# A change to a kernel

A Trainium2 kernel in raw Bass. Each change is traced through the code before it is run; then its result is given, and at the end why.

## The inputs

From the reference program:

~~~python
kernel_name = 'mk_conv_seq_d1_conv_nchw512_015edc'
_drawn_inputs = setup_inputs
def setup_inputs(seed: int = 0):
    np.random.seed(seed)
    _w = jnp.asarray
    def _rec_inputs():
        import jax
        import jax.numpy as jnp
        _gk = jax.random.key(seed)
        x = -9.26e-05 + 0.9999 * jax.random.normal(jax.random.fold_in(_gk, 1), (8, 512, 96, 96), jnp.float32)
        return x
    x = _rec_inputs()
    def _L0_conv_setup():
        import jax, jax.numpy as jnp
        import numpy as np
        N, C, H, W = (8, 512, 96, 96)
        CQK = C // 8
        NEG = -1e+30
        key = jax.random.key(seed)
        ks = jax.random.split(key, 8)
        s = 0.02
        return {'x': jax.random.normal(ks[0], (N, C, H, W), dtype=jnp.float32), 'wq': jax.random.normal(ks[1], (CQK, C), dtype=jnp.float32) * s, 'bq': jax.random.normal(ks[2], (CQK,), dtype=jnp.float32) * s, 'wk': jax.random.normal(ks[3], (CQK, C), dtype=jnp.float32) * s, 'bk': jax.random.normal(ks[4], (CQK,), dtype=jnp.float32) * s, 'wv': jax.random.normal(ks[5], (C, C), dtype=jnp.float32) * s, 'bv': jax.random.normal(ks[6], (C,), dtype=jnp.float32) * s, 'gamma': jnp.float32(0.5)}
    _L0_conv_all = _L0_conv_setup()
    _L0_conv_in = {k: v for k, v in _L0_conv_all.items() if k in ('wq', 'bq', 'wk', 'bk', 'wv', 'bv', 'gamma', )}
    del _L0_conv_all
    return {
        "x": x,
        "L0_conv_wq": _L0_conv_in["wq"],
        "L0_conv_bq": _L0_conv_in["bq"],
        "L0_conv_wk": _L0_conv_in["wk"],
        "L0_conv_bk": _L0_conv_in["bk"],
        "L0_conv_wv": _L0_conv_in["wv"],
        "L0_conv_bv": _L0_conv_in["bv"],
        "L0_conv_gamma": _L0_conv_in["gamma"],
    }
def setup_inputs(seed=0):
    import zlib
    import numpy as np
    out = dict(_drawn_inputs(seed))
    spreads = {}
    factors = {'L0_conv_bq': 8.0, 'L0_conv_bk': 8.0, 'L0_conv_bv': 5.513}
    for name, (base, spread) in spreads.items():
        noise = np.random.default_rng([zlib.crc32(name.encode()), seed]).standard_normal(out[name].shape)
        drawn = base * np.exp(spread * noise) if base else spread * noise
        out[name] = jnp.asarray(drawn.astype(out[name].dtype))
    for name, factor in factors.items():
        out[name] = (out[name] * factor).astype(out[name].dtype)
    return out
~~~

## The kernel

This version passes the check below. Parts that the changes do not touch are left out, as marked.

~~~python
from contextlib import ExitStack
import concourse.bass as bass
from concourse import mybir
F32 = mybir.dt.float32
F32R = mybir.dt.float32r
F16 = mybir.dt.float16
BF16 = mybir.dt.bfloat16
U32 = mybir.dt.uint32
ALU = mybir.AluOpType
ACT = mybir.ActivationFunctionType
AX = mybir.AxisListType
P = 128
N, C, H, W = 8, 512, 96, 96
CQ = C // 8
S = 96
CH = C // P
L = 4
BL = L * S
NB = S // L
PX = H * W
XR = 4
CP = XR * 4
NP = P // CP
PS = NB // NP
KEPT = 2
POOL_CH = 2
SPILT = CH - KEPT
NEG = -1e30
P_SCALE = 4096.0
X_SCALE = 4096.0
TINY = 2.0 ** -100
EXPONENT = 0x7F800000
def walk(eng, step, tail):
    for t in range(XR):
        step(t, t)
    with eng.Fori(1, NB // XR) as j:
        for u in range(XR):
            step(j * XR + u, XR + u)
    for t in range(NB, NB + tail):
        step(t, t)
def loop(eng, step, unroll):
    with eng.Fori(0, NB // unroll) as j:
        for u in range(unroll):
            step(j * unroll + u, u, j)
def inside(k):
    return 0 <= k < NB
def criss_cross(nc, x, wqkT, bqk, wvT, bv, gamma, out):
    ctx = ExitStack()
    with ctx:
        def sb(name, shape, dt):
            return ctx.enter_context(nc.sbuf_tensor(name, shape, dt))
        def sem(name):
            return ctx.enter_context(nc.semaphore(name))
        row_exp_dram = nc.dram_tensor("row_exp_dram", (S, NB, BL), F32, kind="Internal").ap()
        spill_dram = nc.dram_tensor("spill_dram", (SPILT, P, PX), F32, kind="Internal").ap()
        x_rows = x.rearrange("n (c p) (b l) w -> n b p c (l w)", p=P, l=L)
        out_rows = out.rearrange("n (c p) (b l) w -> n b p c (l w)", p=P, l=L)
        x_cols = x.rearrange("n (g c) y w -> n g y c w", c=CP)
        wv_hi = sb("wv_hi", [P, CH, C], F32R)
        wv_lo = sb("wv_lo", [P, CH, C], F32R)
        wqk_hi = sb("wqk_hi", [P, CH, P], F32R)
        wqk_lo = sb("wqk_lo", [P, CH, P], F32R)
        ident = sb("ident", [P, P], F32)
        ident_bf = sb("ident_bf", [S, S], BF16)
        neg_diag = sb("neg_diag", [S, L, S], BF16)
        bqk_sb = sb("bqk_sb", [P, 1], F32)
        gamma_sb = sb("gamma_sb", [P, 1], F32)
        bv_sb = sb("bv_sb", [P, CH], F32)
        gbv = sb("gbv", [P, CH], F32)
        x_ring = sb("x_ring", [P, XR, CH * BL], F32)
        x_amax = sb("x_amax", [P, NB], F32)
        scale_sb = sb("scale_sb", [P, 8], F32)
        amax1, amax_all, x_scale, x_unscale, power = (scale_sb[:, i:i + 1] for i in range(5))
        neg_max = sb("neg_max", [S, 2, L], F32)
        exp_sum = sb("exp_sum", [S, 2, L], F32)
        nmax = sb("nmax", [S, 2 * S], F32)
        esum = sb("esum", [S, 2 * S], F32)
        row_nmax, col_nmax = nmax[:, 0:S], nmax[:, S:2 * S]
        row_sum, col_sum = esum[:, 0:S], esum[:, S:2 * S]
        row_factor = sb("row_factor", [S, S], F32)
        col_factor = sb("col_factor", [S, S], F32)
        weight = sb("weight", [S, 2, BL], F32)
        kept = sb("kept", [P, KEPT, PX], F32)
        qk_all = kept[:, 0, :]
        col_exp = kept[0:S, 1, :]
        LOWER = 2 * PX * 2 // 4
        UPPER = 2 * S * P * 2 // 4
        area = sb("area", [P, LOWER + UPPER], F32)
        AREA = nc.lookup_mloc(area).addr
        def part(at, name, shape, dt, parts=P):
            return nc.alloc_sbuf_tensor_at(name, [parts, *shape], dt, offset=AREA + 4 * at)
        HALF = CH * BL
        xr_hi = [part(i * HALF, f"xr_hi{i}", [CH, BL], F32R) for i in range(2)]
        xr_lo = [part((2 + i) * HALF, f"xr_lo{i}", [CH, BL], F32R) for i in range(2)]
        at = 4 * HALF
        row_exp = [part(at + i * BL, f"row_exp{i}", [L, S], F32, S) for i in range(4)]
        av = part(at, "av", [CH, BL], F32)
        at += 4 * BL
        qk = [part(at + i * BL, f"qk{i}", [BL], F32) for i in range(2)]
        k_low = [part(at + (2 + i) * BL, f"k_low{i}", [BL], F32, CQ) for i in range(2)]
        spill_in = [part(at + i * SPILT * BL, f"spill_in{i}", [SPILT, BL], F32) for i in range(2)]
# ... lines 102 to 117 left out
        row_exp_in = [part(at + i * BL, f"row_exp_in{i}", [BL], F32, S) for i in range(2)]
        at += 2 * BL
        roww_hi = [part(at + i * BL // 2, f"roww_hi{i}", [BL], F16, S) for i in range(2)]
        at += BL
        roww_lo = [part(at + i * BL // 2, f"roww_lo{i}", [BL], F16, S) for i in range(2)]
        at += BL
        assert at <= LOWER + UPPER
        bank = [ctx.enter_context(nc.psum_tensor(f"bank{i}", [P, 512], F32)) for i in range(8)]
        qk_ps = [bank[0][:, 0:BL], bank[1][:, 0:BL]]
        e_ps = [bank[2][0:S, 0:BL], bank[3][0:S, 0:BL]]
        stat_ps = bank[4][0:S, 0:2 * S]
        factor_ps = bank[5][0:S, 0:S]
        colw_ps = [bank[6][0:S, 0:BL], bank[7][0:S, 0:BL]]
        col_ps = [bank[i][:, 0:BL] for i in range(4)]
        xt_ps = [bank[4][0:S, :], bank[5][0:S, :]]
        roww_ps = bank[6][0:S, 0:BL]
        row_ps = [bank[0][:, 0:BL], bank[1][:, 0:BL]]
        v_ps = [bank[2][:, 0:BL], bank[3][:, 0:BL]]
        SEED = 1
        s_const = sem("const_loaded")
        s_gamma = sem("gamma_loaded")
        s_id0 = sem("ident_cleared")
# ... lines 140 to 146 left out
        s_xlo2 = sem("xr_lo_second_ready")
        s_amax = sem("x_amax_ready")
        s_qk = sem("qk_projected")
        s_qkev = sem("qk_evacuated")
        s_big = sem("qk_kept")
        s_colqk = sem("qk_column_ready")
        s_klow = sem("k_low_ready")
        s_e = sem("energy_ready")
        s_nmax = sem("neg_max_ready")
        s_exp = sem("exp_ready")
        s_stat = sem("stats_kept")
        s_passed = sem("waits_passed")
        s_mkept = sem("neg_max_kept")
        s_rstore = [sem(f"row_exp_stored{i}") for i in range(XR)]
# ... lines 161 to 192 left out
        AMAX_AT, SCALE_AT, MAX_AT, COL_FACTOR_AT, CHAIN = 1, 6, 10, 16, 17
        XPI = 2 * NB + CH * NP
        LPS = XPI // XR
        def x_loaded(eng, n, first, b, k):
            eng.wait_ge(s_xin[k % XR], 16 * (n * LPS + first // XR + (b - k % XR) // XR + 1)
                        if isinstance(b, int) else (n * LPS + first // XR + 1) * 16 + (b - k % XR) * (16 // XR))
        def slot_stored(eng, sems, n, b, k):
            eng.wait_ge(sems[k % XR], 16 * SEED + n * (16 * NB // XR) + (b - k % XR) * (16 // XR))
        def all_stored(eng, sems, n):
            for s in sems:
                eng.wait_ge(s, 16 * SEED + n * (16 * NB // XR))
        def alone(eng):
            eng.sem_inc(s_passed, 1)
        block = ctx.enter_context(nc.Block())
        @block.sync
        def _(sp):
# ... lines 209 to 218 left out
            def load_rows(n, b, k):
                sp.dma_start(x_ring[:, k % XR, :].rearrange("p (c n) -> p c n", c=CH),
                             x_rows[n, b]).then_inc(s_xin[k % XR], 16)
            def load_cols(n, i, k):
                sp.dma_start(x_ring[0:S, k % XR, :].rearrange("p (c n) -> p c n", c=CP),
                             x_cols[n, i]).then_inc(s_xin[k % XR], 16)
            def image(n, more):
                def rows_step(t, k):
                    if k >= XR:
                        sp.wait_ge(s_xlo, n * NB + t - (XR - 1))
                        sp.wait_ge(s_xlo2, n * NB + t - (XR - 1))
                        sp.wait_ge(s_amax, n * NB + t - (XR - 1))
                        if inside(k):
                            load_rows(n, t, k)
                        else:
                            load_cols(n, t - NB, k)
                    if inside(k - 4):
                        sp.wait_ge(s_exp, n * (2 * NB) + t - 3)
                        sp.dma_start(row_exp_dram[:, t - 4, :],
                                     row_exp[k % 4][:, :, :].rearrange("p l n -> p (l n)")).then_inc(s_rstore[k % 4], 16)
                walk(sp, rows_step, 4)
                for g in range(CH):
# ... lines 241 to 281 left out
            with sp.Fori(0, N - 1) as n:
                image(n, True)
            image(N - 1, False)
            all_stored(sp, s_store, N)
        @block.gpsimd
        def _(pool):
            pool.memset(ident[:, :], 0.0).then_inc(s_id0, 1)
            pool.memset(ident_bf[:, :], 0.0).then_inc(s_id0, 1)
            pool.memset(neg_diag[:, :, :], 0.0).then_inc(s_id0, 1)
            pool.wait_ge(s_id0, 3)
            pool.affine_select(out=ident[:, :], in_=ident[:, :], compare_op=ALU.not_equal, fill=1.0, base=0,
                               pattern=[[-1, P]], channel_multiplier=1).then_inc(s_id, 1)
            pool.affine_select(out=ident_bf[:, :], in_=ident_bf[:, :], compare_op=ALU.not_equal, fill=1.0, base=0,
                               pattern=[[-1, S]], channel_multiplier=1).then_inc(s_id, 1)
            pool.affine_select(out=neg_diag[:, :, :], in_=neg_diag[:, :, :], compare_op=ALU.not_equal, fill=NEG,
                               base=0, pattern=[[0, L], [-1, S]], channel_multiplier=1).then_inc(s_id, 1)
            with pool.Fori(0, N) as n:
                def rows_step(t, k):
                    if inside(k):
                        x_loaded(pool, n, 0, t, k)
                        pool.wait_ge(s_xhi, n * NB + t + 1)
                        pool.tensor_tensor(xr_lo[k % 2][:, 0:POOL_CH, :].rearrange("p c n -> p (c n)"),
                                           x_ring[:, k % XR, 0:POOL_CH * BL],
                                           xr_hi[k % 2][:, 0:POOL_CH, :].rearrange("p c n -> p (c n)").bitcast(F32),
                                           ALU.subtract).then_inc(s_xlo, 1)
                    if inside(k - 1):
                        pool.wait_ge(s_qkev, n * NB + t)
                        alone(pool)
                        pool.tensor_copy(qk_all[:, bass.ds((t - 1) * BL, BL)], qk[(k - 1) % 2][:, :]).then_inc(s_big, 1)
                walk(pool, rows_step, 1)
                pool.wait_ge(s_dve, n * CHAIN + AMAX_AT)
                alone(pool)
                pool.partition_all_reduce(amax_all, amax1, P, bass.bass_isa.ReduceOp.max).then_inc(s_sall, 1)
                qk_by_col = qk_all.rearrange("p (y x) -> p x y", x=S)
                pool.wait_ge(s_big, (n + 1) * NB)
                alone(pool)
                def cols_step(t, k, j):
                    pool.wait_ge(s_e, n * (2 * NB) + NB + t - 1)
                    alone(pool)
                    pool.tensor_copy(qk[k % 2][:, :].rearrange("p (l y) -> p l y", l=L),
                                     qk_by_col[:, bass.ds(t * L, L), :]).then_inc(s_colqk, 1)
                loop(pool, cols_step, XR)
                pool.wait_ge(s_colf, n + 1)
                col_exp3 = col_exp.rearrange("p (x y) -> p x y", y=S)
                def colw_step(t, k):
                    if k >= 2:
                        pool.wait_ge(s_cwT, n * NB + t - 1)
                    pool.tensor_tensor(weight[:, k % 2, :].rearrange("p (l n) -> p l n", l=L),
                                       col_exp3[:, bass.ds(t * L, L), :],
                                       col_factor[:, bass.ds(t * L, L)].unsqueeze(2).to_broadcast([S, L, S]),
                                       ALU.mult).then_inc(s_cw, 1)
                walk(pool, colw_step, 0)
                pool.wait_ge(s_dve, (n + 1) * CHAIN)
                def out_step(t, k):
                    if inside(k):
# ... lines 337 to 341 left out
                        pool.tensor_tensor(weight[:, k % 2, :].rearrange("p (l n) -> p l n", l=L),
                                           row_exp_in[k % 2][:, :].rearrange("p (l n) -> p l n", l=L),
                                           row_factor[:, bass.ds(t * L, L)].unsqueeze(2).to_broadcast([S, L, S]),
                                           ALU.mult).then_inc(s_rw, 1)
                    if inside(k - 2):
                        for c in range(CH):
                            pool.wait_ge(s_avhi, n * (CH * NB) + (t - 2) * CH + c + 1)
                            pool.tensor_tensor(av_lo[k % 2][:, c, :], av[:, c, :],
                                               av_hi[k % 2][:, c, :].bitcast(F32), ALU.subtract).then_inc(s_avlo, 1)
                walk(pool, out_step, 2)
        @block.scalar
        def _(act):
            act.wait_ge(s_gamma, 16)
            act.wait_ge(s_const, 64)
            wv_in = x_ring[:, 0:2, :].rearrange("p s n -> p (s n)")[:, 0:CH * C].rearrange("p (c n) -> p c n", c=CH)
            wqk_in = x_ring[:, 2, 0:CH * P].rearrange("p (c n) -> p c n", c=CH)
            act.activation(wv_hi[:, :, :], wv_in, ACT.Copy, scale=gamma_sb[:, 0:1]).then_inc(s_whi, 1)
            act.activation(wqk_hi[:, :, :], wqk_in, ACT.Copy).then_inc(s_whi, 1)
            with act.Fori(0, N) as n:
                def exps(t, k, first, dest):
                    act.wait_ge(s_nmax, n * (2 * NB) + first + t + 1)
                    for r in range(L):
                        last = act.activation(dest[:, r, :], e_ps[k % 2][:, r * S:(r + 1) * S], ACT.Exp,
                                              bias=neg_max[:, k % 2, r:r + 1], accum_out=exp_sum[:, k % 2, r:r + 1])
                    last.then_inc(s_exp, 1)
                def rows_step(t, k):
                    if inside(k):
                        x_loaded(act, n, 0, t, k)
                        if k >= 2:
                            act.wait_ge(s_qk, n * NB + t - 1)
                        act.activation(xr_hi[k % 2][:, :, :].rearrange("p c n -> p (c n)"), x_ring[:, k % XR, :],
                                       ACT.Copy).then_inc(s_xhi, 1)
                    if inside(k - 1):
                        act.wait_ge(s_qk, n * NB + t)
                        if k - 1 >= 2:
                            act.wait_ge(s_big, n * NB + t - 2)
                            act.wait_ge(s_e, n * (2 * NB) + t - 2)
                        act.activation(qk[(k - 1) % 2][:, :], qk_ps[(k - 1) % 2], ACT.Identity,
                                       bias=bqk_sb[:, 0:1]).then_inc(s_qkev, 1)
                    if inside(k - 2):
                        if k - 2 >= 4:
                            slot_stored(act, s_rstore, n, t - 2, k - 2)
                        if k - 2 >= 2:
                            act.wait_ge(s_stat, n * (2 * NB) + t - 3)
                        exps(t - 2, k, 0, row_exp[(k - 2) % 4][:, :, :])
                walk(act, rows_step, 2)
                col_exp3 = col_exp.rearrange("p (x y) -> p x y", y=S)
                def split_piece(g, i, k):
                    x_loaded(act, n, NB + g * NP, i, k)
                    act.activation(xc_hi[:, :, bass.ds(i * CP, CP)].rearrange("p x c -> p c x"),
                                   x_ring[0:S, k % XR, :].rearrange("p (c n) -> p c n", c=CP), ACT.Copy,
                                   scale=x_scale[0:S, :]).then_inc(s_xchi, 1)
                act.wait_ge(s_dve, n * CHAIN + SCALE_AT)
                def cols_step(t, k, j):
                    if k % PS == 0:
                        split_piece(0, j * XR + k // PS, k // PS)
                    act.wait_ge(s_stat, n * (2 * NB) + NB + t - 1)
                    exps(t, k, NB, col_exp3[:, bass.ds(t * L, L), :])
                loop(act, cols_step, PS * XR)
                act.wait_ge(s_dve, n * CHAIN + MAX_AT)
                act.activation(row_nmax, row_nmax, ACT.Exp).then_inc(s_fexp, 1)
                act.activation(row_factor[:, :], row_factor[:, :], ACT.Exp).then_inc(s_fexp, 1)
                all_stored(act, s_rstore, n + 1)
                def colw_step(t, k):
                    act.wait_ge(s_cwT, n * NB + t + 1)
                    act.activation(colw_hi[:, bass.ds(t * L, L), :],
                                   colw_ps[k % 2].rearrange("p (l n) -> p l n", l=L), ACT.Copy).then_inc(s_cwhi, 1)
                walk(act, colw_step, 0)
                for g in range(CH):
                    if g >= KEPT:
                        act.wait_ge(s_spill[g - KEPT], n * 16 + 16)
                    kept_by_col = kept[:, g % KEPT, :].rearrange("p (y x) -> p x y", x=S)
                    with act.Fori(0, NB // 4) as j:
                        for u in (0, 2):
                            act.wait_ge(s_col, SEED + n * (CH * NB) + g * NB + j * 4 + u + 1)
                            act.activation(kept_by_col[:, bass.ds(j * (4 * L) + u * L, L), :],
                                           col_ps[u].rearrange("p (l n) -> p l n", l=L), ACT.Copy,
                                           scale=x_unscale).then_inc(s_evA, 1)
# ... lines 420 to 423 left out
                def out_step(t, k):
# ... lines 425 to 431 left out
                    for r in range(4):
# ... lines 433 to 436 left out
                        if inside(k - 1):
# ... lines 438 to 440 left out
                            act.activation(av_hi[(k - 1) % 2][:, r, :], av[:, r, :], ACT.Copy).then_inc(s_avhi, 1)
                walk(act, out_step, 1)
        @block.vector
        def _(dve):
            wv_in = x_ring[:, 0:2, :].rearrange("p s n -> p (s n)")[:, 0:CH * C].rearrange("p (c n) -> p c n", c=CH)
            wqk_in = x_ring[:, 2, 0:CH * P].rearrange("p (c n) -> p c n", c=CH)
            dve.wait_ge(s_const, 64)
            dve.wait_ge(s_gamma, 16)
# ... lines 449 to 453 left out
                                     op1=ALU.subtract).then_inc(s_wlo, 1)
            dve.tensor_tensor(wqk_lo[:, :, :], wqk_in, wqk_hi[:, :, :].bitcast(F32), ALU.subtract).then_inc(s_wlo, 1)
            with dve.Fori(0, N) as n:
                def lower_k(t, k, first):
                    if k >= 2 or first:
                        dve.wait_ge(s_e, n * (2 * NB) + first + t - 1)
                    dve.tensor_copy(k_low[k % 2][:, :], qk[k % 2][CQ:2 * CQ, :]).then_inc(s_klow, 1)
                def line_max(b, k):
                    dve.wait_ge(s_e, n * (2 * NB) + b + 1)
                    if k >= 2:
                        dve.wait_ge(s_exp, n * (2 * NB) + b - 1)
                    dve.tensor_reduce(neg_max[:, k % 2, :], e_ps[k % 2].rearrange("p (l n) -> p l n", l=L), AX.X,
                                      ALU.max, negate=True).then_inc(s_nmax, 1)
                    dve.wait_ge(s_nmax, n * (2 * NB) + b + 1)
                    dve.tensor_copy(nmax[:, bass.ds(b * L, L)], neg_max[:, k % 2, :]).then_inc(s_mkept, 1)
                def line_sum(b, k):
                    dve.wait_ge(s_exp, n * (2 * NB) + b + 1)
                    dve.tensor_copy(esum[:, bass.ds(b * L, L)], exp_sum[:, k % 2, :]).then_inc(s_stat, 1)
                def rows_step(t, k):
                    if inside(k):
                        x_loaded(dve, n, 0, t, k)
                        dve.tensor_reduce(x_amax[:, bass.ds(t, 1)], x_ring[:, k % XR, :], AX.X, ALU.max,
                                          apply_absolute_value=True).then_inc(s_amax, 1)
                        dve.wait_ge(s_xhi, n * NB + t + 1)
                        dve.tensor_tensor(xr_lo[k % 2][:, POOL_CH:CH, :].rearrange("p c n -> p (c n)"),
                                          x_ring[:, k % XR, POOL_CH * BL:CH * BL],
                                          xr_hi[k % 2][:, POOL_CH:CH, :].rearrange("p c n -> p (c n)").bitcast(F32),
                                          ALU.subtract).then_inc(s_xlo2, 1)
                    if inside(k - 1):
                        dve.wait_ge(s_qkev, n * NB + t)
                        lower_k(t - 1, k - 1, 0)
                    if inside(k - 2):
                        line_max(t - 2, k - 2)
                    if inside(k - 3):
                        line_sum(t - 3, k - 3)
                walk(dve, rows_step, 1)
                done = [0]
                def chain(ins):
                    done[0] += 1
                    ins.then_inc(s_dve, 1)
                    dve.wait_ge(s_dve, n * CHAIN + done[0])
                dve.wait_ge(s_amax, (n + 1) * NB)
                chain(dve.tensor_reduce(amax1, x_amax[:, :], AX.X, ALU.max))
                assert done[0] == AMAX_AT
                dve.wait_ge(s_sall, n + 1)
                chain(dve.tensor_scalar(amax_all, amax_all, TINY, None, ALU.max))
                chain(dve.tensor_scalar(power.bitcast(U32), amax_all.bitcast(U32), EXPONENT, None, ALU.bitwise_and))
                chain(dve.tensor_scalar(x_scale.bitcast(U32), amax_all.bitcast(U32), EXPONENT, EXPONENT,
# ... lines 502 to 505 left out
                def split_piece(g, i, k):
                    dve.wait_ge(s_xchi, n * (CH * NP) + g * NP + i + 1)
                    cols = xc_lo[:, :, bass.ds(i * CP, CP)], xc_hi[:, :, bass.ds(i * CP, CP)]
                    lo, hi = (v.rearrange("p x c -> p c x") for v in cols)
                    dve.scalar_tensor_tensor(out=lo, in0=x_ring[0:S, k % XR, :].rearrange("p (c n) -> p c n", c=CP),
                                             scalar=x_scale[0:S, :], in1=hi, op0=ALU.mult,
                                             op1=ALU.subtract).then_inc(s_xclo, 1)
                def cols_step(t, k, j):
                    dve.wait_ge(s_colqk, n * NB + t + 1)
                    lower_k(t, k, NB)
                    line_max(NB + t - 1, 4 + k - 1)
                    line_sum(NB + t - 2, 4 + k - 2)
                    if k % PS == 0:
                        split_piece(0, j * XR + k // PS, k // PS)
                alone(dve)
                loop(dve, cols_step, PS * XR)
                line_max(2 * NB - 1, 2 * NB - 1)
                line_sum(2 * NB - 2, 2 * NB - 2)
                line_sum(2 * NB - 1, 2 * NB - 1)
                dve.wait_ge(s_mkept, (n + 1) * (2 * NB))
                dve.wait_ge(s_stat, (n + 1) * (2 * NB))
                dve.wait_ge(s_statT, n + 1)
                joint = weight[:, 0, 0:S]
                col_sumT = weight[:, 0, S:2 * S]
                chain(dve.tensor_tensor(joint, stat_ps[:, 0:S], row_nmax, ALU.min))
                chain(dve.tensor_copy(col_sumT, stat_ps[:, S:2 * S]))
                chain(dve.tensor_tensor(row_nmax, joint, row_nmax, ALU.subtract))
                chain(dve.tensor_tensor(row_factor[:, :], joint, stat_ps[:, 0:S], ALU.subtract))
                assert done[0] == MAX_AT
                dve.wait_ge(s_fexp, 2 * n + 2)
# ... lines 536 to 544 left out
                dve.wait_ge(s_fT, n + 1)
                dve.tensor_copy(col_factor[:, :], factor_ps).then_inc(s_colf, 1)
                def colw_step(t, k):
                    dve.wait_ge(s_cwhi, n * NB + t + 1)
                    dve.tensor_tensor(colw_lo[:, bass.ds(t * L, L), :],
                                      colw_ps[k % 2].rearrange("p (l n) -> p l n", l=L),
                                      colw_hi[:, bass.ds(t * L, L), :], ALU.subtract).then_inc(s_cwlo, 1)
                walk(dve, colw_step, 0)
                for g in range(CH):
# ... lines 554 to 567 left out
                def out_step(t, k):
# ... lines 569 to 571 left out
                    for r in range(4):
# ... lines 573 to 577 left out
                        if inside(k - 1):
# ... lines 579 to 585 left out
                            else:
                                col = kept[:, r % KEPT, bass.ds((t - 1) * BL, BL)]
                            dve.scalar_tensor_tensor(out=av[:, r, :], in0=row_ps[r % 2], scalar=x_unscale, in1=col,
                                                     op0=ALU.mult, op1=ALU.add).then_inc(s_av, 1)
                        if inside(k - 2):
                            dve.wait_ge(s_v, SEED + n * (CH * NB) + (t - 2) * CH + r + 1)
                            res = x_ring[:, (k - 2) % XR, r * BL:(r + 1) * BL]
                            dve.scalar_tensor_tensor(out=res, in0=v_ps[r % 2], scalar=gbv[:, r:r + 1], in1=res,
                                                     op0=ALU.add, op1=ALU.add).then_inc(s_out, 1)
                walk(dve, out_step, 2)
        @block.tensor
        def _(pe):
            for s in (s_v, s_col, s_evA, s_evD):
                pe.sem_inc(s, SEED)
            pe.wait_ge(s_id, 3)
            pe.wait_ge(s_wlo, 2)
            with pe.Fori(0, N) as n:
                def energies(t, k, first, masked):
                    pe.wait_ge(s_klow, n * (2 * NB) + first + t + 1)
                    if k >= 2 or first:
                        pe.wait_ge(s_exp, n * (2 * NB) + first + t - 1)
                    if masked:
                        pe.matmul(e_ps[k % 2], ident_bf[:, :], neg_diag[:, :, :].rearrange("p l n -> p (l n)"),
                                  start=True, stop=False)
                    for r in range(L):
                        line = slice(r * S, (r + 1) * S)
                        last = pe.matmul(e_ps[k % 2][:, line], qk[k % 2][0:CQ, line], k_low[k % 2][:, line],
                                         start=not masked, stop=not masked or r == L - 1)
                    last.then_inc(s_e, 1)
                def rows_step(t, k):
                    if inside(k):
                        pe.wait_ge(s_xlo, n * NB + t + 1)
                        pe.wait_ge(s_xlo2, n * NB + t + 1)
                        if k >= 2:
                            pe.wait_ge(s_qkev, n * NB + t - 1)
                        for c in range(CH):
                            for i, (w, m) in enumerate(((wqk_hi, xr_hi), (wqk_lo, xr_hi), (wqk_hi, xr_lo))):
                                last = pe.matmul(qk_ps[k % 2], w[:, c, :], m[k % 2][:, c, :],
                                                 start=c == 0 and i == 0, stop=c == CH - 1 and i == 2)
                        last.then_inc(s_qk, 1)
                    if inside(k - 1):
                        energies(t - 1, k - 1, 0, False)
                walk(pe, rows_step, 1)
                def cols_step(t, k, j):
                    energies(t, k, NB, True)
                loop(pe, cols_step, XR)
                pe.wait_ge(s_stat, (n + 1) * (2 * NB))
                pe.wait_ge(s_mkept, (n + 1) * (2 * NB))
                pe.transpose(stat_ps[:, 0:S], col_nmax, ident[0:S, 0:S])
                pe.transpose(stat_ps[:, S:2 * S], col_sum, ident[0:S, 0:S]).then_inc(s_statT, 1)
                pe.wait_ge(s_dve, n * CHAIN + COL_FACTOR_AT)
                pe.transpose(factor_ps, weight[:, 0, S:2 * S], ident[0:S, 0:S]).then_inc(s_fT, 1)
                def colw_step(t, k):
                    pe.wait_ge(s_cw, n * NB + t + 1)
                    if k >= 2:
                        pe.wait_ge(s_cwlo, n * NB + t - 1)
                    for r in range(L):
                        line = slice(r * S, (r + 1) * S)
                        last = pe.transpose(colw_ps[k % 2][:, line], weight[:, k % 2, line], ident[0:S, 0:S])
                    last.then_inc(s_cwT, 1)
                walk(pe, colw_step, 0)
                pe.wait_ge(s_cwlo, (n + 1) * NB)
                alone(pe)
                with pe.Fori(0, CH) as g:
                    pe.wait_ge(s_xclo, n * (CH * NP) + g * NP + NP)
                    pe.wait_ge(s_evA, SEED + n * (CH * NB // 2) + g * (NB // 2))
                    pe.wait_ge(s_evD, SEED + n * (CH * NB // 2) + g * (NB // 2))
                    for b in range(NB):
# ... lines 654 to 656 left out
                        for r in range(L):
                            col = b * L + r
                            for i, (w, m) in enumerate(((xc_hi, colw_hi), (xc_hi, colw_lo), (xc_lo, colw_hi))):
                                last = pe.matmul(col_ps[b % 4][:, r * S:(r + 1) * S], w[:, col, :], m[:, col, :],
                                                 start=i == 0, stop=i == 2)
                        last.then_inc(s_col, 1)
                def out_step(t, k):
                    if inside(k):
# ... lines 665 to 667 left out
                        for r in range(L):
                            line = slice(r * S, (r + 1) * S)
                            last = pe.transpose(roww_ps[:, line], weight[:, k % 2, line], ident[0:S, 0:S])
                        last.then_inc(s_rwT, 1)
                        x_loaded(pe, n, NB + CH * NP, t, k)
                    for r in range(4):
                        if inside(k):
                            if k >= 1 or r >= 2:
                                pe.wait_ge(s_xtlo, n * (L * NB) + t * L + r - 1)
                            for c in range(CH):
                                last = pe.transpose(xt_ps[r % 2][:, c * P:(c + 1) * P],
                                                    x_ring[:, k % XR, c * BL + r * S:c * BL + (r + 1) * S],
                                                    ident[:, :])
                            last.then_inc(s_xT, 1)
                        if inside(k - 1):
                            s = (k - 1) % 2
# ... lines 684 to 688 left out
                            for row in range(L):
                                line = slice(row * S, (row + 1) * S)
                                for i, (w, m) in enumerate(((xt_hi, roww_hi), (xt_hi, roww_lo), (xt_lo, roww_hi))):
                                    last = pe.matmul(row_ps[r % 2][:, line], w[s][:, row, r * P:(r + 1) * P],
                                                     m[s][:, line], start=i == 0, stop=i == 2)
                            last.then_inc(s_row, 1)
                        if inside(k - 2):
                            s = (k - 2) % 2
                            if k - 2 >= 1 or r >= 2:
                                pe.wait_ge(s_out, n * (CH * NB) + (t - 2) * CH + r - 1)
                            for c in range(CH):
                                if r == 0:
                                    pe.wait_ge(s_avlo, n * (CH * NB) + (t - 2) * CH + c + 1)
                                for i, (w, m) in enumerate(((wv_hi, av_hi), (wv_lo, av_hi), (wv_hi, av_lo))):
                                    last = pe.matmul(v_ps[r % 2], w[:, c, r * P:(r + 1) * P], m[s][:, c, :],
                                                     start=c == 0 and i == 0, stop=c == CH - 1 and i == 2)
                            last.then_inc(s_v, 1)
                walk(pe, out_step, 2)
def kernel(**inputs):
# ... lines 708 to 721 left out
    for name, a in laid.items():
        arrays[f"in_{name}"] = a
        args.append(nc.dram_tensor(f"in_{name}", a.shape, _mybir.dt.from_np(a.dtype), kind="ExternalInput").ap())
    args.append(nc.dram_tensor("out_0", (N, C, H, W), _mybir.dt.float32, kind="ExternalOutput").ap())
# ... lines 726 to 729 left out
~~~

## The check

Each version is built for the chip and then run in the instruction-level simulator with its race detector on. The run must end, and the outputs must be finite and agree with the reference within bounds. A version can fail by a data race, a semaphore race, a deadlock, NaN or inf, wrong values, a read of memory that it has not written, or a refusal by the build. The simulator fills memory that was never written with NaN and refuses most reads of bytes that still belong to an earlier tile. The race detector takes semaphore waits and drains, with what follows from them, as order. Queue order serves between TensorE's matmuls and transposes, except in the row-tile case below; on another engine it does not order a compute instruction's write after an earlier compute instruction's read, whatever the distance. It also counts as data races, when nothing orders them, two engines on one PSUM bank and 32-partition quadrant, reads included; two matmuls from different row tiles of one tiling mode into one bank and quadrant; and two Pool instructions in which different Q7 cores both read or both write the same 16 partitions, the cores being counted from each operand's start partition. A wait on an engine's compute instruction covers its earlier compute instructions. Most reads of SBUF or PSUM bytes last written under another tensor's name are refused, padding included.

## Change 1, to the kernel above

~~~diff
--- before.py
+++ after.py
@@ -71,8 +71,8 @@
         x_amax = sb("x_amax", [P, NB], F32)
         scale_sb = sb("scale_sb", [P, 8], F32)
         amax1, amax_all, x_scale, x_unscale, power = (scale_sb[:, i:i + 1] for i in range(5))
-        neg_max = sb("neg_max", [S, 2, L], F32)
-        exp_sum = sb("exp_sum", [S, 2, L], F32)
+        neg_max = sb("neg_max", [S, 4, L], F32)
+        exp_sum = sb("exp_sum", [S, 4, L], F32)
         nmax = sb("nmax", [S, 2 * S], F32)
         esum = sb("esum", [S, 2 * S], F32)
         row_nmax, col_nmax = nmax[:, 0:S], nmax[:, S:2 * S]
@@ -124,10 +124,10 @@
         assert at <= LOWER + UPPER
         bank = [ctx.enter_context(nc.psum_tensor(f"bank{i}", [P, 512], F32)) for i in range(8)]
         qk_ps = [bank[0][:, 0:BL], bank[1][:, 0:BL]]
-        e_ps = [bank[2][0:S, 0:BL], bank[3][0:S, 0:BL]]
-        stat_ps = bank[4][0:S, 0:2 * S]
-        factor_ps = bank[5][0:S, 0:S]
-        colw_ps = [bank[6][0:S, 0:BL], bank[7][0:S, 0:BL]]
+        e_ps = [bank[2 + i][0:S, 0:BL] for i in range(4)]
+        stat_ps = bank[6][0:S, 0:2 * S]
+        factor_ps = bank[7][0:S, 0:S]
+        colw_ps = [bank[4][0:S, 0:BL], bank[5][0:S, 0:BL]]
         col_ps = [bank[i][:, 0:BL] for i in range(4)]
         xt_ps = [bank[4][0:S, :], bank[5][0:S, :]]
         roww_ps = bank[6][0:S, 0:BL]
@@ -304,11 +304,11 @@
                                            x_ring[:, k % XR, 0:POOL_CH * BL],
                                            xr_hi[k % 2][:, 0:POOL_CH, :].rearrange("p c n -> p (c n)").bitcast(F32),
                                            ALU.subtract).then_inc(s_xlo, 1)
-                    if inside(k - 1):
-                        pool.wait_ge(s_qkev, n * NB + t)
+                    if inside(k - 2):
+                        pool.wait_ge(s_qkev, n * NB + t - 1)
                         alone(pool)
-                        pool.tensor_copy(qk_all[:, bass.ds((t - 1) * BL, BL)], qk[(k - 1) % 2][:, :]).then_inc(s_big, 1)
-                walk(pool, rows_step, 1)
+                        pool.tensor_copy(qk_all[:, bass.ds((t - 2) * BL, BL)], qk[k % 2][:, :]).then_inc(s_big, 1)
+                walk(pool, rows_step, 2)
                 pool.wait_ge(s_dve, n * CHAIN + AMAX_AT)
                 alone(pool)
                 pool.partition_all_reduce(amax_all, amax1, P, bass.bass_isa.ReduceOp.max).then_inc(s_sall, 1)
@@ -361,8 +361,8 @@
                 def exps(t, k, first, dest):
                     act.wait_ge(s_nmax, n * (2 * NB) + first + t + 1)
                     for r in range(L):
-                        last = act.activation(dest[:, r, :], e_ps[k % 2][:, r * S:(r + 1) * S], ACT.Exp,
-                                              bias=neg_max[:, k % 2, r:r + 1], accum_out=exp_sum[:, k % 2, r:r + 1])
+                        last = act.activation(dest[:, r, :], e_ps[k % 4][:, r * S:(r + 1) * S], ACT.Exp,
+                                              bias=neg_max[:, k % 4, r:r + 1], accum_out=exp_sum[:, k % 4, r:r + 1])
                     last.then_inc(s_exp, 1)
                 def rows_step(t, k):
                     if inside(k):
@@ -371,20 +371,19 @@
                             act.wait_ge(s_qk, n * NB + t - 1)
                         act.activation(xr_hi[k % 2][:, :, :].rearrange("p c n -> p (c n)"), x_ring[:, k % XR, :],
                                        ACT.Copy).then_inc(s_xhi, 1)
-                    if inside(k - 1):
-                        act.wait_ge(s_qk, n * NB + t)
-                        if k - 1 >= 2:
-                            act.wait_ge(s_big, n * NB + t - 2)
-                            act.wait_ge(s_e, n * (2 * NB) + t - 2)
-                        act.activation(qk[(k - 1) % 2][:, :], qk_ps[(k - 1) % 2], ACT.Identity,
+                    if inside(k - 2):
+                        act.wait_ge(s_qk, n * NB + t - 1)
+                        if k - 2 >= 2:
+                            act.wait_ge(s_big, n * NB + t - 3)
+                            act.wait_ge(s_e, n * (2 * NB) + t - 3)
+                        act.activation(qk[k % 2][:, :], qk_ps[k % 2], ACT.Identity,
                                        bias=bqk_sb[:, 0:1]).then_inc(s_qkev, 1)
-                    if inside(k - 2):
-                        if k - 2 >= 4:
-                            slot_stored(act, s_rstore, n, t - 2, k - 2)
-                        if k - 2 >= 2:
-                            act.wait_ge(s_stat, n * (2 * NB) + t - 3)
-                        exps(t - 2, k, 0, row_exp[(k - 2) % 4][:, :, :])
-                walk(act, rows_step, 2)
+                    if inside(k - 4):
+                        if k - 4 >= 4:
+                            slot_stored(act, s_rstore, n, t - 4, k - 4)
+                            act.wait_ge(s_stat, n * (2 * NB) + t - 7)
+                        exps(t - 4, k - 4, 0, row_exp[k % 4][:, :, :])
+                walk(act, rows_step, 4)
                 col_exp3 = col_exp.rearrange("p (x y) -> p x y", y=S)
                 def split_piece(g, i, k):
                     x_loaded(act, n, NB + g * NP, i, k)
@@ -395,7 +394,7 @@
                 def cols_step(t, k, j):
                     if k % PS == 0:
                         split_piece(0, j * XR + k // PS, k // PS)
-                    act.wait_ge(s_stat, n * (2 * NB) + NB + t - 1)
+                    act.wait_ge(s_stat, n * (2 * NB) + NB + t - 3)
                     exps(t, k, NB, col_exp3[:, bass.ds(t * L, L), :])
                 loop(act, cols_step, PS * XR)
                 act.wait_ge(s_dve, n * CHAIN + MAX_AT)
@@ -460,33 +459,33 @@
                     dve.tensor_copy(k_low[k % 2][:, :], qk[k % 2][CQ:2 * CQ, :]).then_inc(s_klow, 1)
                 def line_max(b, k):
                     dve.wait_ge(s_e, n * (2 * NB) + b + 1)
-                    if k >= 2:
-                        dve.wait_ge(s_exp, n * (2 * NB) + b - 1)
-                    dve.tensor_reduce(neg_max[:, k % 2, :], e_ps[k % 2].rearrange("p (l n) -> p l n", l=L), AX.X,
+                    if k >= 4:
+                        dve.wait_ge(s_exp, n * (2 * NB) + b - 3)
+                    dve.tensor_reduce(neg_max[:, k % 4, :], e_ps[k % 4].rearrange("p (l n) -> p l n", l=L), AX.X,
                                       ALU.max, negate=True).then_inc(s_nmax, 1)
                     dve.wait_ge(s_nmax, n * (2 * NB) + b + 1)
-                    dve.tensor_copy(nmax[:, bass.ds(b * L, L)], neg_max[:, k % 2, :]).then_inc(s_mkept, 1)
+                    dve.tensor_copy(nmax[:, bass.ds(b * L, L)], neg_max[:, k % 4, :]).then_inc(s_mkept, 1)
                 def line_sum(b, k):
                     dve.wait_ge(s_exp, n * (2 * NB) + b + 1)
-                    dve.tensor_copy(esum[:, bass.ds(b * L, L)], exp_sum[:, k % 2, :]).then_inc(s_stat, 1)
+                    dve.tensor_copy(esum[:, bass.ds(b * L, L)], exp_sum[:, k % 4, :]).then_inc(s_stat, 1)
                 def rows_step(t, k):
                     if inside(k):
                         x_loaded(dve, n, 0, t, k)
-                        dve.tensor_reduce(x_amax[:, bass.ds(t, 1)], x_ring[:, k % XR, :], AX.X, ALU.max,
-                                          apply_absolute_value=True).then_inc(s_amax, 1)
                         dve.wait_ge(s_xhi, n * NB + t + 1)
                         dve.tensor_tensor(xr_lo[k % 2][:, POOL_CH:CH, :].rearrange("p c n -> p (c n)"),
                                           x_ring[:, k % XR, POOL_CH * BL:CH * BL],
                                           xr_hi[k % 2][:, POOL_CH:CH, :].rearrange("p c n -> p (c n)").bitcast(F32),
                                           ALU.subtract).then_inc(s_xlo2, 1)
-                    if inside(k - 1):
-                        dve.wait_ge(s_qkev, n * NB + t)
-                        lower_k(t - 1, k - 1, 0)
+                        dve.tensor_reduce(x_amax[:, bass.ds(t, 1)], x_ring[:, k % XR, :], AX.X, ALU.max,
+                                          apply_absolute_value=True).then_inc(s_amax, 1)
                     if inside(k - 2):
-                        line_max(t - 2, k - 2)
+                        dve.wait_ge(s_qkev, n * NB + t - 1)
+                        lower_k(t - 2, k - 2, 0)
                     if inside(k - 3):
-                        line_sum(t - 3, k - 3)
-                walk(dve, rows_step, 1)
+                        line_max(t - 3, k - 3)
+                    if inside(k - 5):
+                        line_sum(t - 5, k - 5)
+                walk(dve, rows_step, 2)
                 done = [0]
                 def chain(ins):
                     done[0] += 1
@@ -514,14 +513,14 @@
                     dve.wait_ge(s_colqk, n * NB + t + 1)
                     lower_k(t, k, NB)
                     line_max(NB + t - 1, 4 + k - 1)
-                    line_sum(NB + t - 2, 4 + k - 2)
+                    line_sum(NB + t - 3, 4 + k - 3)
                     if k % PS == 0:
                         split_piece(0, j * XR + k // PS, k // PS)
                 alone(dve)
                 loop(dve, cols_step, PS * XR)
                 line_max(2 * NB - 1, 2 * NB - 1)
-                line_sum(2 * NB - 2, 2 * NB - 2)
-                line_sum(2 * NB - 1, 2 * NB - 1)
+                for b in range(2 * NB - 3, 2 * NB):
+                    line_sum(b, b)
                 dve.wait_ge(s_mkept, (n + 1) * (2 * NB))
                 dve.wait_ge(s_stat, (n + 1) * (2 * NB))
                 dve.wait_ge(s_statT, n + 1)
@@ -602,14 +601,14 @@
             with pe.Fori(0, N) as n:
                 def energies(t, k, first, masked):
                     pe.wait_ge(s_klow, n * (2 * NB) + first + t + 1)
-                    if k >= 2 or first:
-                        pe.wait_ge(s_exp, n * (2 * NB) + first + t - 1)
+                    if k >= 4 or first:
+                        pe.wait_ge(s_exp, n * (2 * NB) + first + t - 3)
                     if masked:
-                        pe.matmul(e_ps[k % 2], ident_bf[:, :], neg_diag[:, :, :].rearrange("p l n -> p (l n)"),
+                        pe.matmul(e_ps[k % 4], ident_bf[:, :], neg_diag[:, :, :].rearrange("p l n -> p (l n)"),
                                   start=True, stop=False)
                     for r in range(L):
                         line = slice(r * S, (r + 1) * S)
-                        last = pe.matmul(e_ps[k % 2][:, line], qk[k % 2][0:CQ, line], k_low[k % 2][:, line],
+                        last = pe.matmul(e_ps[k % 4][:, line], qk[k % 2][0:CQ, line], k_low[k % 2][:, line],
                                          start=not masked, stop=not masked or r == L - 1)
                     last.then_inc(s_e, 1)
                 def rows_step(t, k):
@@ -623,9 +622,9 @@
                                 last = pe.matmul(qk_ps[k % 2], w[:, c, :], m[k % 2][:, c, :],
                                                  start=c == 0 and i == 0, stop=c == CH - 1 and i == 2)
                         last.then_inc(s_qk, 1)
-                    if inside(k - 1):
-                        energies(t - 1, k - 1, 0, False)
-                walk(pe, rows_step, 1)
+                    if inside(k - 2):
+                        energies(t - 2, k - 2, 0, False)
+                walk(pe, rows_step, 2)
                 def cols_step(t, k, j):
                     energies(t, k, NB, True)
                 loop(pe, cols_step, XR)
~~~

### Trace

1. Diff in order.
- `neg_max`, `exp_sum`: two slots become four.
- PSUM: `e_ps` takes banks 2-5, `stat_ps` 6, `factor_ps` 7, `colw_ps` 4 and 5.
- Pool: the `qk_all` copy lags 2 steps, tail 2.
- ACT: `exps` uses `k % 4`; evacuation lags 2; exps lag 4 under `k - 4 >= 4` guards; tail 4; column `s_stat` bound is t - 3.
- DVE: `line_max`/`line_sum` use `k % 4`, threshold 4; `x_amax` reduce moves after `xr_lo`; lags 2, 3, 5, tail 2; column `line_sum` lags 3; three closing sums.
- PE: `energies` uses four banks, threshold 4, `s_exp` t - 3, lag 2, tail 2.

2. Space. In bytes per partition: `x_ring` 24576, `wv` 16384, `wqk` 4096, `kept` 73728, `area` 4*(9216+12288) = 86016, `weight` 3072, identities and `neg_diag` 1472, `nmax`/`esum` 1536, factors 768, biases 40, `x_amax` 96, `scale_sb` 32, the two grown rings 128. The sum is 211944. The usable size in the Trainium skill's SBUF page is about 208 KiB, 212992. The change adds 64 bytes, and rounding of the few small tensors to 32 bytes adds roughly 100. It fits.

3. Slot parity. `walk` gives k = t for 0..3, k = 4..7 for t = 4..23, then k = t in the tail. Lag 2: b = t-2 has b%2 = k%2. Lag 4: b%4 = k%4, so `row_exp[k % 4]` is right and SP's `row_exp[k % 4]` at `t - 4` matches. DVE passes k-3 and k-5 explicitly. Columns: `line_max(NB+t-1, 4+k-1)` at t=0 gives 23, slot 3; `line_sum(NB+t-3, 4+k-3)` gives 21, slot 1. The unroll is PS*XR = 12, a multiple of 4; PE's is 4. All agree.

4. Coverage of lines. DVE rows run t=0..25: max 0..22, sum 0..20. Columns t=0..23: max 23..46, sum 21..44. After: max 47, sums 45, 46, 47. Each of 48 occurs once, so `s_stat` and `s_mkept` reach 48 per image.

5. Are ACT's waits lost in the steady loop? `if k - 4 >= 4` is false for k=4..7, so at t=8 (b=4) neither `slot_stored` nor `s_stat` is waited on. For `exp_sum`: writing slot 0 at b=4 needs `line_sum(0)`. `exps` waits `s_nmax` >= 5; `line_max(4)` is in DVE step 7, and `line_sum(0)` in step 5. A wait on an engine's compute instruction covers its earlier compute instructions. Generally sum(b-4) is at DVE step b+1 and max(b) at b+3. Closed. In the tail, t=24 waits `s_stat` >= 17, which is sum(16), slot 0.

6. The same guard for `row_exp`. At ACT step t, b=t-4 overwrites the slot of store t-8. ACT first waits `x_loaded` for load t, which SP issues after store t-5 on the same queue. The Trainium skill's DMA page says that when a later descriptor of one queue on one engine completes, an earlier one has finished reading; 96 and 128 partitions both spread over 16 engines. A WAR needs only the read. The old loop had no `slot_stored` for k-2 = 2, 3 either, where load t stood against store t-6; the distance is now larger. Tail t=24 waits 16 + 20*4 = 96: seed plus stores 0, 4, 8, 12, 16. Store 20 cannot exist before exp(20), so no later increment can fill that count.

7. PE reuse of `e_ps`: `energies(t-2, k-2)` has k-2 = 2..5, so t=8 (b=6, bank 4) skips the `s_exp` wait. exp(2) must be over. PE step 8 has waited `s_xlo` >= 9, from Pool after `s_xhi` >= 9, an ACT instruction in step 8 after step 7's exp(3). exp(2) waited for max(2), so both readers are past. In general exp(t-5) is covered and exp(t-6) is needed. In the tail, k-2 = 22, 23 waits directly.

8. DVE reuse of `neg_max`: rows pass k-3 = 1..4, so b=5 at t=8 has no `s_exp` wait. `s_xhi` >= 9 covers exp(3), and exp(1) is needed. In columns, k=0 gives 3, no wait: t=12, b=35 needs exp(31). `line_max` waits `s_e` >= 36; energy(35) waited `s_exp` >= 32, which is exp(31). For b=23, energy(23) waited >= 20, exp(19). DVE's own read by `tensor_copy` of b-4 is not ordered by the queue, but energy(b) waited `s_klow`, issued after that copy (step b+2 against b-1). Closed.

9. `qk` and `qk_ps`. ACT evac(b) at step b+2 waits `s_big` >= b-1 and `s_e` >= b-1, so copy and energy b-2 are done, and k_low's read through `s_klow`. Projection t waits `s_qkev` >= t-1, evac(t-2). `k_low` waits `s_e` >= b-1. Pool's first column write waits `s_big` full and energy(22).

10. Moved `x_amax`: SP still waits `s_xlo`, `s_xlo2` and `s_amax` >= t-3 before reloading a slot. The chain waits for all 24.

11. Cycle? Steady step t: ACT xhi(t) needs projection t-2; evac(t-2) needs copy and energy t-4; exp(t-4) needs max(t-4), DVE step t-1, needing energy(t-4), PE step t-2. DVE sum(t-5) needs exp from ACT step t-1. PE energy(t-2) needs klow(t-2), DVE step t, needing evac(t-2). SP load t follows store t-5, needing exp(t-5), ACT step t-1. Nothing points forward.

12. Transition. ACT tail: step 26 exp(22) needs max(22), DVE step 25. Step 27 exp(23) needs max(23), in DVE column step 0. Before that DVE needs `s_sall`; Pool needs evac(23), ACT step 25, which precedes it. Pool column 0 needs energy(22). DVE does `line_max(23)`, then sum(21), already exponentiated, then `split_piece`, whose `s_xchi` follows exp(23). No cycle. In columns exp(NB+t) needs sum(NB+t-4), DVE step t-1; good.

13. Banks. `stat_ps` and `colw_ps` writes follow `s_stat` full, so banks 4 and 5 have no energy reader. `xt_ps` in 4 and 5 follows `s_cwlo` full, covering ACT through `s_cwhi`. `roww_ps` in 6 follows DVE's reads of `stat_ps`, earlier than `s_cwlo`. The next image's energies in 2-5 follow `s_xlo`/`s_xlo2`, which Pool and DVE issue only after their output walks and after ACT's `s_xhi`, which follows ACT's output walk. The masked matmul has start=True over all 384 columns, and later ones accumulate.

14. Parts of `out_step`, `image` and DVE's chain are unprinted; nothing rests on them. No fault was found. The riskiest access is ACT's `row_exp` write without `slot_stored`, closed by `x_loaded(act, n, 0, t, k)`; next is the `e_ps` rewrite, closed by `pe.wait_ge(s_xlo, n * NB + t + 1)`. The forecast is a pass.

Verdict before the run: it passes the check (chance of passing: 90 in 100).

### Result

The version deadlocked.

~~~text
DeadlockException: Deadlock detected!
simulate(): machine quiescent with 5 timeline(s) still parked — deadlock:
  Core 0: ACT waits for DVE, DVE waits for ACT.
  The program has branches, so an instruction said to be still to come may never run.
  Core 0: ACT is stuck at I-1971 (EventSemaphore, just before kernel.py:364): stats_kept (Sem123) is 16 and must be >= 17. DVE I-3360 (TensorCopy, kernel.py:470) adds 1 on each pass of its loop, and DVE is stuck in that loop at I-3471; 19 more instructions would add to it.
  Core 0: DVE is stuck at I-3471 (EventSemaphore, just before kernel.py:459): qk_evacuated (Sem116) is 23 and must be >= 24. ACT I-1810 (Activation, kernel.py:379) adds 1 on each pass of its loop, and ACT is stuck in that loop at I-1971; 7 more instructions would add to it.
  Core 0: SP is stuck at I-250 (DMACopy, kernel.py:237): exp_ready (Sem122) is 20 and must be >= 21. ACT I-1858 (Activation, kernel.py:364) adds 1 on each pass of its loop, and ACT is stuck in that loop at I-1971; 19 more instructions would add to it.
  Core 0: PE is stuck at I-5235 (RegisterAlu, just before kernel.py:611): k_low_ready (Sem119) is 23 and must be >= 24. DVE I-3251 (TensorCopy, kernel.py:459) adds 1 on each pass of its loop, and DVE is stuck in that loop at I-3471; 19 more instructions would add to it.
  Core 0: PL is stuck at I-1345 (EventSemaphore, just before kernel.py:310): qk_evacuated (Sem116) is 23 and must be >= 24. ACT I-1810 (Activation, kernel.py:379) adds 1 on each pass of its loop, and ACT is stuck in that loop at I-1971; 7 more instructions would add to it.
~~~

## Trying a fix

ACT needs `s_stat` >= 17 and has 16. With n = 0 that is `t - 7` at t = 24, in the `walk` tail before exps(20). DVE is in tail step 25, wanting `s_qkev` >= 24, which ACT gives in its own step 25. SP, PE and Pool wait behind these two.

By step 24 DVE should have kept sums 0 to 19, that is 20, but four are missing. `walk` reuses k = 4..7 for t = 4..23, and `if inside(k - 5):` is false at k = 4. The build so drops `line_sum` at t = 4, rightly, but also at t = 8, 12, 16 and 20: sums 3, 7, 11 and 15. The change's lag of 5 exceeds the XR = 4 peeled steps.

A repair must emit every sum once. Lag 4 fits the peel; stopping it at k = NB leaves sum 21 to `cols_step`. No other printed lag passes 4.

~~~diff
--- before.py
+++ after.py
@@ -484,6 +484,6 @@
                     if inside(k - 3):
                         line_max(t - 3, k - 3)
-                    if inside(k - 5):
-                        line_sum(t - 5, k - 5)
+                    if inside(k - 4) and k <= NB:
+                        line_sum(t - 4, k - 4)
                 walk(dve, rows_step, 2)
                 done = [0]
~~~

Rows now keep sums 0..20 at steps 4..24, columns 21..44, the close 45..47: 48 in all. `line_sum(t - 4)` needs exps(t - 4) of ACT step t, which needs the maximum of DVE step t - 1, so no cycle forms. ACT's rewrite of an `exp_sum` slot stays covered: sum b - 4 is in DVE step b, maximum b in step b + 3. Space is unchanged. The remaining risk is a race later on that the deadlock hid, chiefly in the `row_exp` reuse. Chance of passing: 88 in 100.

The patched version passed the check.

The pass confirms that every sum now runs once and that no race was hidden, as the forecast had feared for `row_exp`. It is a cure, though not run on a chip. It gives up one step of the change's lag: DVE waits for exps(t - 4) in step t. ACT's `if k - 4 >= 4:`, false at k = 4..7, still leaves both waits out of the steady loop, and needs no repair: maximum b comes after sum b - 4 on DVE, and ACT waits for load b + 4, which on each ring writes after the earlier store b - 4 has read.

## Why change 1 failed

The deciding rule comes from the code: `walk` builds its steady steps once, with constant k, so a guard that is false for one of them is false on every pass, and a lag above the peel loses work. Before the change the largest lag in these rows was 4, SP's `inside(k - 4)`, and DVE's was 3, so k - lag never fell below 0 in the loop. The unmet waits do not depend on timing, so a chip would hang too (not run).

The trace in hindsight. Step 4 went wrong: "DVE rows run t=0..25: max 0..22, sum 0..20" and "Each of 48 occurs once". It took t - 5 at both ends and did not evaluate `inside(k - 5)` at k = 4. With `step(j * XR + u, XR + u)`, one steady pass run by hand at t = 8 shows `inside(-1)`. The real count is 44 per image, so the later `s_stat` wait for 48 could not pass either.

Step 5 saw that k stays 4..7, but applied it only to ACT's waits. Its general claim "sum(b-4) is at DVE step b+1" is false for lines 3, 7, 11 and 15, and its "17, which is sum(16)" should be the 17th executed sum, `line_sum(20)` at t = 25. Step 3 checked the slot parity of k - 5 and not its sign.

Step 11's "Nothing points forward" holds for the steady loop, where ACT has no `s_stat` wait, but it does not cover the tail. Step 12's "No cycle" rests on the missing sums: ACT at t = 24 needs DVE at t = 25, which needs ACT at t = 25. Its "exp(NB+t) needs sum(NB+t-4), DVE step t-1" is false too: with four sums short, the wait for NB+t-3 would need DVE column step t+3, whose sum(NB+t) itself needs exp(NB+t). Step 14's "No fault was found" and its forecast inherit these errors. In the patched version the count of step 4 comes true.

To carry over. When a software-pipelined step is given a larger lag, evaluate its guard for each constant k of the steady loop; a lag greater than the number of peeled steps silently drops work on the passes after the first, so count executed increments against the tail's waits.
